# A change to a kernel

A Trainium2 kernel in raw Bass. Each change is traced through the code before it is run; then its result is given, and at the end why.

## The inputs

From the reference program:

~~~python
kernel_name = 'mk_decoder_preln_d2_seqx_r8_73dbb5'
~~~

The reference program's inputs, by name, type and shape:

~~~text
x: float32 [16, 56, 256]
ctx_2048: float32 [16, 1500, 256]
mask_BxSx4224_bf0: bool [16, 56, 528]
L0_attn_W_qkv: float32 [8192, 256]
L0_attn_W_z: float32 [4096, 256]
L0_attn_W_b: float32 [32, 256]
L0_attn_W_a: float32 [32, 256]
L0_attn_conv_w: float32 [8192, 4]
L0_attn_dt_bias: float32 [32]
L0_attn_A_log: float32 [32]
L0_attn_norm_w: float32 [128]
L0_attn_W_out: float32 [256, 4096]
L0_xattn_wq: float32 [256, 256]
L0_xattn_wk: float32 [256, 256]
L0_xattn_wv: float32 [256, 256]
L0_xattn_wo: float32 [256, 256]
L0_ffn_gate_w: float32 [8, 256]
L0_ffn_w1: float32 [8, 512, 256]
L0_ffn_w2: float32 [8, 256, 512]
L0_ffn_w3: float32 [8, 512, 256]
L1_attn_Wq: float32 [256, 256]
L1_attn_bq: float32 [256]
L1_attn_Wk: float32 [128, 256]
L1_attn_bk: float32 [128]
L1_attn_Wv: float32 [128, 256]
L1_attn_bv: float32 [128]
L1_attn_Wo: float32 [256, 256]
L1_attn_bo: float32 [256]
L1_attn_rand_matrix: float32 [8, 16]
L1_xattn_Wq: float32 [256, 2048]
L1_xattn_Wk: float32 [256, 512]
L1_xattn_Wv: float32 [256, 512]
L1_xattn_Wo: float32 [2048, 256]
L1_xattn_q_norm_w: float32 [128]
L1_xattn_k_norm_w: float32 [128]
L1_ffn_W_r: float32 [8, 256]
L1_ffn_b_r: float32 [8]
L1_ffn_W1: float32 [1024, 256]
L1_ffn_b1: float32 [1024]
L1_ffn_W2: float32 [256, 1024]
L1_ffn_b2: float32 [256]
L1_ffn_A1: float32 [8, 8, 256]
L1_ffn_B1: float32 [8, 1024, 8]
L1_ffn_A2: float32 [8, 8, 1024]
L1_ffn_B2: float32 [8, 256, 8]
~~~

## The kernel

This version passes the check below. Parts that the changes do not touch are left out, as marked.

~~~python
from collections import namedtuple
from contextlib import ExitStack
import numpy as np
import concourse.bass as bass
from concourse import mybir
F32 = mybir.dt.float32
F32R = mybir.dt.float32r
ALU = mybir.AluOpType
ACT = mybir.ActivationFunctionType
AX = mybir.AxisListType
BATCH, SEQ, HID = 16, 56, 256
PAIRS = BATCH // 2
PT = 2 * SEQ
# ... lines 14 to 27 left out
CTX, KT = 1500, 125
NKT = CTX // KT
# ... lines 30 to 37 left out
XH, XKV, XD = 16, 4, 128
# ... lines 39 to 41 left out
def sb(nc, ctx, name, shape, dt=F32):
    return ctx.enter_context(nc.sbuf_tensor(f"{name}_sb", list(shape), dt))
# ... lines 44 to 49 left out
def sems(nc, ctx, tag, names, pairs=""):
# ... lines 51 to 70 left out
def store_result(nc, k, out):
    with ExitStack() as ctx:
        s = sems(nc, ctx, "end", "stored")
        block = ctx.enter_context(nc.Block())
        @block.sync
        def _(sp):
            sp.dma_start(out.rearrange("(p q) d -> q p d", q=PT), k.x[:]).then_inc(s.stored, 16)
            sp.wait_ge(s.stored, 16)
def layernorm(nc, k, tag, loads):
    with ExitStack() as ctx:
# ... lines 81 to 125 left out
        def _(act):
            for b in (0, 2):
                act.wait_ge(s.turned, b + 1)
                nc.scalar.copy(k.xnT[:, b % CC, (b // CC) * HALF:(b // CC + 1) * HALF],
                               ps[:, b, 0:HALF]).then_inc(s.copied, 1)
def overlap_view(tensor, base, count, width):
    first = tensor[:, base, 0:width]
    return bass.AP(tensor=first.tensor, offset=first.offset, ap=[list(first.ap[0]), [1, count], [1, width]])
# ... lines 134 to 190 left out
def gdn_project(nc, k, t, grp, s, ctx):
# ... lines 192 to 214 left out
    def _(pe):
        def project(h, n, q):
# ... lines 217 to 242 left out
        def turn_values(h, n, tiles):
            for q in tiles:
# ... lines 245 to 253 left out
        for new, old, n in heads():
            for part in range(4):
                for e in range(2):
                    if new is not None:
                        project(new, n, 2 * part + e)
                    if old is not None and part == 0:
                        norms(old, n - 1, e)
                if old is not None:
                    if part < 2:
                        products(old, n - 1, (2 * part, 2 * part + 1))
                    else:
                        turn_values(old, n - 1, (2 * part - 4, 2 * part - 3))
    @block.scalar
    def _(act):
        for h in range(GK):
# ... lines 269 to 271 left out
            for q in range(8):
# ... lines 273 to 279 left out
                nc.scalar.copy(raw[:, tile, half * PAIRS:(half + 1) * PAIRS, KC - 1:],
# ... lines 281 to 284 left out
    def _(dve):
# ... lines 286 to 310 left out
        def values(h, n, tiles):
            dve.wait_ge(s.roots, 2 * n + 2)
            for q in tiles:
                dve.wait_ge(s.v_turned[h % 2], 4 * (grp * 2 + h // 2) + q + 1)
                nc.vector.tensor_tensor(k.v[:, h * VPK + q // 2, (q % 2) * HPAIRS:(q % 2 + 1) * HPAIRS, :],
                                        psv[0:PT, q % 2, :].rearrange("q (p d) -> q p d", p=HPAIRS),
                                        nk[:, (q % 2) * HPAIRS:(q % 2 + 1) * HPAIRS].unsqueeze(2)
                                        .broadcast_to([PT, HPAIRS, 128]), ALU.mult).then_inc(s.v_done, 1)
        nc.vector.memset(raw[:, :, :, 0:KC - 1], 0.0).then_inc(s.padded, 1)
        dve.wait_ge(s.padded, grp + 1)
        for new, old, n in heads():
            for part in range(4):
                if old is not None:
                    if part == 0:
                        norms(old, n - 1)
                    if part < 2:
                        mask(old, n - 1, (2 * part, 2 * part + 1))
                    else:
                        values(old, n - 1, (2 * part - 4, 2 * part - 3))
# ... lines 330 to 332 left out
    def _(pool):
        for new, old, n in heads():
            if old is not None:
# ... lines 336 to 338 left out
                nc.gpsimd.tensor_tensor(k.rnq[:, old, :], nsq[:, 1, :], k.minus_half[0:PT, 0:PAIRS],
# ... lines 340 to 476 left out
def gdn_output(nc, k, t, grp, s, ctx):
# ... lines 478 to 564 left out
    def _(act):
        for i in range(UNITS + 6):
            u = i
            if u < UNITS:
# ... lines 569 to 571 left out
                nc.scalar.copy(y[:, u % 3, :], ps[0:PT, Y[u % 2], :]).then_inc(s.y_ready, 1)
# ... lines 573 to 578 left out
            if 0 <= u < UNITS:
# ... lines 580 to 582 left out
                nc.scalar.copy(ogT[:, u % 2, :], ps[:, T, 0:4 * PT]).then_inc(s.ogT, 1)
# ... lines 584 to 644 left out
def gated_delta_rule(nc, k, t):
    with ExitStack() as ctx:
        k.beta = sb(nc, ctx, "beta", [PT, PAIRS, NV])
        k.logdecay = sb(nc, ctx, "logdecay", [PT, PAIRS, NV])
        k.after = sb(nc, ctx, "after", [PT, PT])
# ... lines 650 to 653 left out
        k.v = sb(nc, ctx, "values", [PT, GV, PAIRS, 128])
# ... lines 655 to 659 left out
        k.scratch_a = nc.dram_tensor("scratch_a", [2, 2, SYS, BLK, BLK], F32, kind="Internal").ap()
        k.scratch_t = nc.dram_tensor("scratch_t", [2, 2, SYS, BLK, BLK], F32, kind="Internal").ap()
# ... lines 662 to 675 left out
def context_projections(nc, k, t):
    with ExitStack() as ctx:
# ... lines 678 to 703 left out
        def evacuate(eng, n, copy, scaled):
            eng.wait_ge(s.product, n + 1)
            done = (s.even, s.odd)[n % 2]
            if n < 8:
# ... lines 708 to 710 left out
                else:
                    copy(dst, ps[:, n, 0:HALF]).then_inc(done, 1)
            else:
                copy(k.vnew[:, 2 * (n - 8):2 * (n - 8) + 2, :].rearrange("q b d -> q (b d)"),
                     ps[0:SEQ, n % 8, :]).then_inc(done, 1)
        @block.scalar
        def _(act):
            for n in range(0, 16, 2):
                evacuate(act, n, nc.scalar.copy, nc.scalar.mul)
# ... lines 720 to 723 left out
def context_softmax(nc, k, t):
    SLOTS = 4
    TURNS = BATCH // SLOTS
    KEYS = CTX + SEQ
    SPAN = KEYS // 4
    NT = NKT + 1
    LOW = 7
    with ExitStack() as ctx:
        kv = sb(nc, ctx, "cs_kv", [KT, SLOTS, NKT, HID])
# ... lines 733 to 735 left out
        prob = sb(nc, ctx, "cs_prob", [SEQ, KEYS])
        probn = sb(nc, ctx, "cs_probn", [SEQ, KEYS])
        pT = sb(nc, ctx, "cs_pT", [KT, NT, SEQ])
# ... lines 739 to 742 left out
        ps_t = pb(nc, ctx, "cs_ps_t", 2)
        ps_o = pb(nc, ctx, "cs_ps_o", 1)
        s = sems(nc, ctx, "cs", "scored negmax exped rtotal probn stored q_staged v_staged wo_in")
# ... lines 746 to 750 left out
        ROUNDS = NKT // 4
        def uses(b):
            return ROUNDS if isinstance(b, int) and b == 0 else (ROUNDS + 1) * b + ROUNDS - 1
        def steps(body, eng):
            for j in range(SLOTS):
                body(0, j, j == 0, False)
            with eng.Fori(0, TURNS - 2) as it:
# ... lines 758 to 762 left out
        def _(sp):
            sp.dma_start(k.wo[:], t["c_wo"]).then_inc(s.wo_in, 16)
            sp.wait_ge(s.wo_in, 16)
            with sp.Fori(0, TURNS) as it:
                for j in range(SLOTS):
                    sp.wait_ge(pv_done[j], it)
                    sp.dma_start(kv[:, j], t["context"][it * SLOTS + j].rearrange("(i q) d -> q i d", q=KT))\
                        .then_inc(ctx_in[j], 16)
        @block.tensor
        def _(pe):
            def turn_context(it, j, use, rounds):
                for r in rounds:
# ... lines 775 to 778 left out
                    for e in range(4):
                        last = nc.tensor.transpose(ps_t[:, c, e * KT:(e + 1) * KT],
                                                   kv[:, j, quad * 4 + e, c * 128:(c + 1) * 128],
                                                   k.ident[0:KT, 0:KT])
# ... lines 783 to 794 left out
            def turn_probs(b, use):
                pe.wait_ge(s.probn, b + 1)
                for bank in range(2):
                    pe.wait_ge(copied[bank], use)
                nc.tensor.nop(nofuse=True)
                for bank, tiles in ((0, range(LOW)), (1, range(LOW, NT))):
                    for i in tiles:
                        n = KT if i < NKT else SEQ
                        last = nc.tensor.transpose(ps_t[0:n, bank, (i - tiles[0]) * SEQ:(i - tiles[0] + 1) * SEQ],
                                                   probn[:, i * KT:i * KT + n], k.ident[0:SEQ, 0:SEQ])
                    last.then_inc(turned[bank], 1)
            def values(b, j, use, d):
                if d == 0:
                    for bank in range(2):
                        pe.wait_ge(copied[bank], use)
                    pe.wait_ge(s.stored, b)
                    pe.wait_ge(s.v_staged, b + 1)
                for i in range(NT):
                    n = KT if i < NKT else SEQ
                    v = kv[:, j, i, d * 128:(d + 1) * 128] if i < NKT else vslot[:, j % 2, d * 128:(d + 1) * 128]
                    last = nc.tensor.matmul(ps_o[:, 0, d * SEQ:(d + 1) * SEQ], v, pT[0:n, i, :],
                                            start=(i == 0), stop=(i == NT - 1))
                if d == CC - 1:
                    last.then_inc(pv_done[j], 1)
            def step(it, j, first, last_one):
# ... lines 820 to 827 left out
                if not first:
# ... lines 829 to 832 left out
                if not first:
                    use = use + 1
                    values(b - 1, slot, use, 0)
                if not last_one:
                    turn_context(nit, nslot, use, (0, 1))
                if not first:
                    values(b - 1, slot, use, 1)
                if not last_one:
                    turn_context(nit, nslot, use, range(2, 2 * ROUNDS))
            turn_context(0, 0, 0, range(2 * ROUNDS))
            steps(step, pe)
            use = uses(BATCH) - ROUNDS
            turn_probs(BATCH - 1, use)
            for d in range(CC):
                values(BATCH - 1, SLOTS - 1, use + 1, d)
        def copy_context(eng, copy, rounds, slot, use):
            for r in rounds:
                bank, quad = r % 2, r // 2
                eng.wait_ge(turned[bank], use + quad + 1)
                copy(kvT[:, slot, bank, quad * 500:(quad + 1) * 500], ps_t[:, bank, 0:500])\
                    .then_inc(copied[bank], 1)
        @block.scalar
        def _(act):
            def copy_probs(use):
                act.wait_ge(turned[0], use + 1)
                nc.scalar.copy(pT[:, 0:LOW, :], ps_t[0:KT, 0, 0:LOW * SEQ].rearrange("q (i n) -> q i n", n=SEQ))\
                    .then_inc(copied[0], 1)
                act.wait_ge(turned[1], use + 1)
                nc.scalar.copy(pT[:, LOW:NKT, :], ps_t[0:KT, 1, 0:(NKT - LOW) * SEQ]
                               .rearrange("q (i n) -> q i n", n=SEQ))
                nc.scalar.copy(pT[0:SEQ, NKT, :], ps_t[0:SEQ, 1, (NKT - LOW) * SEQ:(NT - LOW) * SEQ])\
                    .then_inc(copied[1], 1)
            def step(it, j, first, last_one):
                b = it * SLOTS + j
                use = uses(b)
                if not first:
                    copy_probs(use)
# ... lines 870 to 873 left out
                if not last_one:
                    copy_context(act, nc.scalar.copy, (2, 3, 5), (j + 1) % 2, use)
            copy_context(act, nc.scalar.copy, (0, 2, 4), 0, 0)
            steps(step, act)
            copy_probs(uses(BATCH) - ROUNDS)
        @block.vector
        def _(dve):
            def store(b, j, count):
                dve.wait_ge(pv_done[j], count)
                nc.vector.tensor_copy(k.oT[:, :, bass.ts(b, SEQ)],
                                      ps_o[:, 0, 0:CC * SEQ].rearrange("d (c n) -> d c n", c=CC)).then_inc(s.stored, 1)
            def step(it, j, first, last_one):
# ... lines 886 to 890 left out
                after = use if first else use + 1
# ... lines 892 to 896 left out
                if not first:
                    dve.wait_ge(turned[1], use + 1)
                nc.vector.tensor_scalar_mul(probn[:], prob[:], rtotal[:]).then_inc(s.probn, 1)
                if not first:
# ... lines 901 to 907 left out
        def _(pool):
# ... lines 909 to 912 left out
            def values(b, j, count):
                if count is not None:
                    pool.wait_ge(pv_done[(j - 2) % SLOTS], count)
                nc.gpsimd.tensor_copy(vslot[:, j % 2, :], k.vnew[:, b, :]).then_inc(s.v_staged, 1)
            for b in range(SLOTS):
                queries(b, b, b >= 2)
                values(b, b, 1 if b >= 2 else None)
            with pool.Fori(0, TURNS - 1) as it:
                for j in range(SLOTS):
                    b = (it + 1) * SLOTS + j
                    queries(b, j, True)
                    values(b, j, it + (2 if j >= 2 else 1))
# ... lines 925 to 946 left out
def context_attention(nc, k, t):
    with ExitStack() as ctx:
# ... lines 949 to 951 left out
        k.oT = sb(nc, ctx, "ca_oT", [128, CC, TOK])
# ... lines 953 to 955 left out
        add_projection(nc, k, "ca_out", k.wo, k.oT, CC)
def route(nc, k, tag, norm_tag, weight, bias, experts=8, loads=(), awaited=None,
          pool_work=None, act_work=None):
    N = PAIRS * experts
    with ExitStack() as ctx:
# ... lines 961 to 972 left out
        before = sb(nc, ctx, f"{tag}_before", [PT, N, experts])
        operands = [(w[:], weight), (earlier[:], k.t["earlier"])]
        if bias is not None:
            operands.append((brow[:], bias))
# ... lines 977 to 1073 left out
def swiglu_experts(nc, k, t, s):
    FT = F0 // 128
    W13 = CC * F0
    with ExitStack() as ctx:
# ... lines 1078 to 1125 left out
        def _(act):
            with act.Fori(0, E0 // 2) as i:
                for j in range(2):
                    e = i * 2 + j
                    for q in range(Q + 1):
# ... lines 1131 to 1137 left out
                        if q:
                            act.wait_ge(s.hidden, Q * e + q)
                            nc.scalar.copy(tile(hs[:, j, 0], q - 1), hid[:, (q - 1) % 2, :]).then_inc(s.high, 1)
# ... lines 1141 to 1173 left out
def routed_swiglu(nc, k, t):
    with ExitStack() as ctx:
# ... lines 1176 to 1185 left out
        first = ((k.xs[:, 0], k.xs[:, 1], k.xnT[:]), (k.ws[:, 0, 0, 0:W13], k.ws[:, 0, 1, 0:W13], k.raw[:, 0:W13]),
                 (k.ws[:, 0, 0, W13:], k.ws[:, 0, 1, W13:], k.raw[:, W13:]))
        def high_parts(act):
            for high, low, src in first:
                if src is first[1][2]:
                    act.wait_ge(s.raw_in, 16)
                nc.scalar.copy(high, src).then_inc(s.first_high, 1)
        def low_parts(pool):
            for n, (high, low, src) in enumerate(first):
# ... lines 1195 to 1202 left out
def feature_products(nc, k, t):
# ... lines 1204 to 1208 left out
    with ExitStack() as ctx:
# ... lines 1210 to 1267 left out
        def _(act):
            act.wait_ge(s.ssqm, 1)
            nc.scalar.activation(norm[:], ssqm[:], ACT.Sqrt).then_inc(s.norm, 1)
            for p in range(PAIRS):
# ... lines 1272 to 1274 left out
                nc.scalar.copy(rotT[:, p % 2, :], ps[:, p % 2, 0:3 * PT]).then_inc(s.copied, 1)
# ... lines 1276 to 1278 left out
        def _(dve):
# ... lines 1280 to 1285 left out
            for p in range(PAIRS):
# ... lines 1287 to 1289 left out
                nc.vector.tensor_tensor(k.vals[:, p, :], ps[0:PT, p, QKH * AD:], brow[:, QKH * AD:], ALU.add)\
# ... lines 1291 to 1320 left out
def feature_mix(nc, k, t):
    QN, KN = AH * AD, AHKV * AD
    with ExitStack() as ctx:
# ... lines 1324 to 1342 left out
        def _(dve):
            for p in range(PAIRS):
# ... lines 1345 to 1348 left out
                nc.vector.tensor_tensor(prod2[:], score[:, p % 2].unsqueeze(2).broadcast_to([PT, AH, AD, AHKV]),
                                        k.vals[:, p, :].rearrange("q (h d) -> q d h", d=AD).unsqueeze(1)
# ... lines 1351 to 1373 left out
        def _(act):
            for b in range(4):
                act.wait_ge(s.turned, b + 1)
                nc.scalar.mul(k.oT[:, b % CC, (b // CC) * HALF:(b // CC + 1) * HALF], ps[:, b, 0:HALF],
                              2.0 / AD).then_inc(s.copied, 1)
def feature_attention(nc, k, t):
    with ExitStack() as ctx:
        k.vals = sb(nc, ctx, "fa_vals", [PT, PAIRS, AHKV * AD])
        k.feat = sb(nc, ctx, "fa_feat", [PT, PAIRS * QKH, AD])
        k.oT = sb(nc, ctx, "fa_oT", [128, CC, TOK])
        k.bo = sb(nc, ctx, "fa_bo", [PT, HID])
        k.wo = sb(nc, ctx, "fa_wo", [128, CC, HID])
        k.scratch_f = nc.dram_tensor("scratch_f", [BATCH, AH, SEQ, AD], F32, kind="Internal").ap()
        feature_products(nc, k, t)
        feature_mix(nc, k, t)
        add_projection(nc, k, "fa_out", k.wo, k.oT, CC, bias=k.bo[:])
# ... lines 1390 to 1396 left out
def grouped_queries(nc, k, t, pre):
    QUADS = PAIRS * XKV
    with ExitStack() as ctx:
# ... lines 1400 to 1427 left out
        @block.tensor
        def _(pe):
            for u in range(QUADS + 2):
                if u < QUADS:
                    p, g = u // XKV, u % XKV
                    if u >= 4:
                        pe.wait_ge(s.normed, u - 3)
                    for c in range(CC):
                        last = nc.tensor.matmul(ps[0:PT, u % 4, :], k.xnT[:, c, p * PT:(p + 1) * PT],
                                                w[:, c, g * 512:(g + 1) * 512], start=(c == 0), stop=(c == CC - 1))
                    last.then_inc(s.product, 1)
                v = u - 2
                if v >= 0:
                    pe.wait_ge(s.normed, v + 1)
                    if v >= 2:
                        pe.wait_ge(s.copied, v - 1)
                    for h in range(4):
                        last = nc.tensor.transpose(pt[:, v % 2, h * PT:(h + 1) * PT],
                                                   qn[:, v % 2, h * 128:(h + 1) * 128], k.ident[0:PT, 0:PT])
                    last.then_inc(s.turned, 1)
        @block.scalar
        def _(act):
            act.wait_ge(s.weight, 1)
            for u in range(QUADS + 2):
                if u == QUADS // 4:
                    act.wait_ge(pre.w_in, 16)
                    nc.scalar.copy(k.wkv[:, 0], wraw[:]).then_inc(pre.w_high, 1)
                if u < QUADS:
                    act.wait_ge(s.product, u + 1)
                    if u >= 1:
                        act.wait_ge(s.ssq, u)
                    nc.scalar.square(sq[:], ps[0:PT, u % 4, :]).then_inc(s.squared, 1)
                v = u - 2
                if v >= 0:
                    p, g = v // XKV, v % XKV
                    act.wait_ge(s.turned, v + 1)
                    if p >= 2:
                        act.wait_ge(out[p % 2], 16 * (p // 2))
                    nc.scalar.mul(qT[:, p % 2, :, g * 4:(g + 1) * 4, :].rearrange("d j h n -> d h j n"),
                                  pt[:, v % 2, 0:4 * PT].rearrange("d (h j n) -> d h j n", h=4, j=2), nws[:]).then_inc(s.copied, 1)
        @block.gpsimd
        def _(pool):
            split_piece(nc, k, pool, pre, 0, 0)
            for u in range(QUADS):
                if u == QUADS // 2:
                    split_piece(nc, k, pool, pre, 1, 1)
                pool.wait_ge(s.mean, u + 1)
                if u >= 2:
                    pool.wait_ge(s.normed, u - 1)
                nc.gpsimd.tensor_tensor(rms[:, u % 2, :], mean[:, u % 2, :], k.minus_half[0:PT, 0:4], ALU.pow)\
                    .then_inc(s.rms, 1)
        @block.vector
        def _(dve):
            nc.vector.scalar_tensor_tensor(out=nws[:], in0=nw[:, 0:1], scalar=float(XD) ** -0.5, in1=nw[:, 1:2],
                                           op0=ALU.mult, op1=ALU.mult).then_inc(s.weight, 1)
            for u in range(QUADS):
                if u == QUADS // 2:
                    dve.wait_ge(pre.w_high, 1)
                    nc.vector.tensor_tensor(k.wkv[:, 1], wraw[:], k.wkv[:, 0], ALU.subtract).then_inc(pre.w_split, 1)
                dve.wait_ge(s.squared, u + 1)
                if u >= 2:
                    dve.wait_ge(s.mean, u - 1)
                nc.vector.tensor_reduce(ssq[:, u % 2, :], quad(sq[:]), AX.X, ALU.add).then_inc(s.ssq, 1)
                dve.wait_ge(s.ssq, u + 1)
                if u >= 2:
                    dve.wait_ge(s.rms, u - 1)
                nc.vector.tensor_scalar(mean[:, u % 2, :], ssq[:, u % 2, :], 1.0 / XD, 1e-6, ALU.mult, ALU.add)\
                    .then_inc(s.mean, 1)
                dve.wait_ge(s.rms, u + 1)
                if u >= 2:
                    dve.wait_ge(s.turned, u - 1)
                nc.vector.tensor_tensor(quad(qn[:, u % 2, :]), quad(ps[0:PT, u % 4, :]),
                                        rms[:, u % 2, :].unsqueeze(2).broadcast_to([PT, 4, 128]), ALU.mult)\
# ... lines 1501 to 1508 stand in the diff
    with ExitStack() as ctx:
        wo = sb(nc, ctx, "gx_wo", [128, XH, HID])
        wkv, piece = k.wkv, k.piece
        kT = sb(nc, ctx, "gx_kT", [128, 2, XKV, CTX])
        val = sb(nc, ctx, "gx_val", [KT, 2, NKT, XKV * XD])
        qT = sb(nc, ctx, "gx_qT", [128, 2, XH, SEQ])
        oT = sb(nc, ctx, "gx_oT", [128, XH, PT])
        ksq = sb(nc, ctx, "gx_ksq", [KT, 512])
        kssq = sb(nc, ctx, "gx_kssq", [KT, 4])
        kmean = sb(nc, ctx, "gx_kmean", [KT, 4])
# ... lines 1519 to 1525 stand in the diff
        ps_s = pb(nc, ctx, "gx_ps_s", 3)
        ps_t = pb(nc, ctx, "gx_ps_t", 2)
        ps_k = pb(nc, ctx, "gx_ps_k", 1)
        ps_v = pb(nc, ctx, "gx_ps_v", 1)
        ps_o = pb(nc, ctx, "gx_ps_o", 1)
        s = sems(nc, ctx, "gx", "scored negmax exped rtotal probn pv stored projected added "
                 "k_ps v_ps k_sq k_ssq k_mean k_rms k_normed v_copied wo_in", pairs="q_in")
        turned = [sem(nc, ctx, f"gx_turned{j}") for j in range(2)]
        copied = [sem(nc, ctx, f"gx_copied{j}") for j in range(2)]
        block = ctx.enter_context(nc.Block())
        quad = lambda x: x.rearrange("q (v n) -> q v n", v=4)
        TURNS = 2 * NKT + 2 * HP * ROUNDS
        LACKING = ((ROUNDS + 1) // 2, ROUNDS // 2)
        def plan(first, last):
            tasks, n = [], 0
            def turn(kind, e, x):
                nonlocal n
                tasks.append((kind, e, x, n % 2, n // 2))
# ... lines 1544 to 1549 stand in the diff
                    tasks.append(("split", e, tile // QT, None, None))
            if first:
# ... lines 1552 to 1595 stand in the diff
                for kind, e, n, bank, uses in tasks:
                    if isinstance(uses, tuple):
                        uses = [before[b] + uses[b] for b in range(2)]
                    elif uses is not None:
                        uses = before[bank] + uses
                    task(i, kind, e, n, bank, uses)
            run(0, plan(True, False))
            with eng.Fori(0, PAIRS - 2) as i:
                run(i + 1, plan(False, False))
            run(PAIRS - 1, plan(False, True))
            run(PAIRS, ending(), [x + NKT // 2 for x in LACKING])
        def dve_copies(r):
            return r == ROUNDS - 1
        def key_tile(i, e, tile):
            j = e // HP
            return (j + 1) % 2, NKT * (2 * i + j + 1) + tile
        @block.sync
        def _(sp):
            def load(n):
                sp.wait_ge(pre.split, 2 * n)
                sp.dma_start(k.raw[:], t["x_ctxT"][n]).then_inc(pre.raw_in, 16)
            def load_q(i, j, used):
                if used is not None:
                    sp.wait_ge(s.scored, used)
                sp.dma_start(qT[:, j], k.scratch_q[i, :, j]).then_inc(s.q_in[j], 16)
            load(2)
            load_q(0, 0, None)
            sp.dma_start(wo[:], t["x_wo"]).then_inc(s.wo_in, 16)
            for n in range(3, PIECES + 2):
                load(n)
            def pair(i, first, last):
                load_q(i, 1, None if first else 2 * HP * i)
                for q in range(PIECES + 2, PIECES + 3 if last else 3 * PIECES + 2):
                    load(2 * PIECES * i + q)
                    if q == 2 * PIECES + 2:
                        load_q(i + 1, 0, 2 * HP * i + HP)
            pair(0, True, False)
            with sp.Fori(0, PAIRS - 2) as i:
                pair(i + 1, False, False)
            pair(PAIRS - 1, False, True)
        @block.tensor
        def _(pe):
            def make_keys(slot, count, tile, pieces):
                if tile % QT == 0:
                    pe.wait_ge(pre.split, 2 * pieces)
                pe.wait_ge(s.k_normed, count)
                product(ps_k, slot, tile, 0).then_inc(s.k_ps, 1)
            def make_values(slot, count, tile):
                pe.wait_ge(s.v_copied, count)
                product(ps_v, slot, tile, XKV * XD).then_inc(s.v_ps, 1)
            def product(psum, slot, tile, w0):
                lo = tile % QT * KT
                terms = [(c, a, b) for c in range(CC) for a, b in SPLIT_TERMS]
                for c, a, b in terms:
                    last = nc.tensor.matmul(psum[0:KT, 0, :], piece[:, slot, a, c, lo:lo + KT],
                                            wkv[:, b, c, w0:w0 + 512], start=((c, a, b) == terms[0]),
                                            stop=((c, a, b) == terms[-1]))
                return last
            def turn_keys(tile, count, bank, use):
                pe.wait_ge(s.k_normed, count + 1)
                pe.wait_ge(copied[bank], use)
                for g in range(XKV):
                    last = nc.tensor.transpose(ps_t[:, bank, g * KT:(g + 1) * KT],
                                               kn[:, tile % 2, g * 128:(g + 1) * 128], k.ident[0:KT, 0:KT])
                last.then_inc(turned[bank], 1)
            def task(i, kind, e, n, bank, use):
                j, h = e // HP % 2, e % HP
                step = 2 * HP * i + e
                if kind == "scores":
                    if h == 0:
                        pe.wait_ge(s.q_in[j], 16 * i + 16)
                        pe.wait_ge(s.v_copied, NKT * (2 * i + j + 1))
                        for b in range(2):
                            pe.wait_ge(copied[b], use[b])
                    pe.wait_ge(s.exped, step)
                    for b in range(NKS):
                        last = nc.tensor.matmul(ps_s[0:PT, b, 0:KS], qT[:, j, 2 * h:2 * h + 2, :],
                                                kT[:, j, h // 2, b * KS:(b + 1) * KS], start=True, stop=True)
                    last.then_inc(s.scored, 1)
                elif kind == "turn_keys":
                    slot, count = key_tile(i, e, n)
                    turn_keys(n, count, bank, use)
                elif kind == "make_keys":
                    slot, count = key_tile(i, e, n)
                    pn = PIECES * (j + 1) + n // QT
                    make_keys(pn % 2, count, n, 2 * PIECES * i + pn + 1)
                elif kind == "make_values":
                    slot, count = key_tile(i, e, n)
                    make_values((PIECES * (j + 1) + n // QT) % 2, count, n)
                elif kind == "turn_probs":
                    if n == 0:
                        pe.wait_ge(s.probn, step + 1)
                    pe.wait_ge(copied[bank], use)
                    for x in range(QT):
                        last = nc.tensor.transpose(ps_t[0:KT, bank, x * PT:(x + 1) * PT],
                                                   prob[:, e % 2, (n * QT + x) * KT:(n * QT + x + 1) * KT],
# ... lines 1692 to 1698 stand in the diff
                        if x == 0:
                            pe.wait_ge(copied[bank], use[bank] - 1)
# ... lines 1701 to 1712 stand in the diff
                    last.then_inc(s.projected, 1)
            for tile in range(NKT):
                make_keys(tile // QT % 2, tile, tile, tile // QT + 1)
                make_values(tile // QT % 2, tile, tile)
                if tile:
                    turn_keys(tile - 1, tile - 1, (tile - 1) % 2, (tile - 1) // 2)
            turn_keys(NKT - 1, NKT - 1, (NKT - 1) % 2, (NKT - 1) // 2)
            pairs(pe, task)
        def copy_keys(eng, copy, slot, tile, bank, use):
# ... lines 1722 to 1730 stand in the diff
            def square(count):
                act.wait_ge(s.k_ps, count + 1)
                act.wait_ge(s.k_ssq, count)
                nc.scalar.square(ksq[:], ps_k[0:KT, 0, :]).then_inc(s.k_sq, 1)
            def copy_values(slot, tile, count):
                act.wait_ge(s.v_ps, count + 1)
                nc.scalar.copy(val[:, slot, tile, :], ps_v[0:KT, 0, :]).then_inc(s.v_copied, 1)
            def task(i, kind, e, n, bank, use):
                j, h = e // HP % 2, e % HP
                step = 2 * HP * i + e
                if kind == "exp":
                    act.wait_ge(s.negmax, step + 1)
                    nc.scalar.activation(prob[:, e % 2, :].rearrange("q (b n) -> q b n", b=NKS), ps_s[0:PT, :, 0:KS],
                                         ACT.Exp, bias=negmax[:, e % 2:e % 2 + 1],
                                         accum_out=total[:, e % 2:e % 2 + 1]).then_inc(s.exped, 1)
                elif kind == "square_keys":
                    square(key_tile(i, e, n)[1])
                elif kind == "make_values":
                    slot, count = key_tile(i, e, n)
                    copy_values(slot, n, count)
# ... lines 1751 to 1763 stand in the diff
                if tile and (tile - 1) % 2 == 0:
                    copy_keys(act, nc.scalar.copy, 0, tile - 1, 0, (tile - 1) // 2)
            pairs(act, task)
        @block.gpsimd
        def _(pool):
            def root(count):
                pool.wait_ge(s.k_mean, count + 1)
                nc.gpsimd.tensor_tensor(krms[:], kmean[:], k.minus_half[0:KT, 0:4], ALU.pow).then_inc(s.k_rms, 1)
            def task(i, kind, e, n, bank, use):
                if kind == "scale_keys":
                    root(key_tile(i, e, n)[1])
                elif kind == "split":
                    split(2 * PIECES * i + PIECES * (e // HP + 1) + n + 2, (e // HP + 1 + n) % 2)
            def split(n, slot):
                pool.wait_ge(s.v_ps, QT * (n - 1))
                split_piece(nc, k, pool, pre, n, slot)
            for tile in range(NKT):
                root(tile)
                if tile % QT == QT - 1:
                    split(tile // QT + 2, tile // QT % 2)
            pairs(pool, task)
        @block.vector
        def _(dve):
            def sum_keys(count):
                dve.wait_ge(s.k_sq, count + 1)
                nc.vector.tensor_reduce(kssq[:], quad(ksq[:]), AX.X, ALU.add).then_inc(s.k_ssq, 1)
                dve.wait_ge(s.k_ssq, count + 1)
                nc.vector.tensor_scalar(kmean[:], kssq[:], 1.0 / XD, 1e-6, ALU.mult, ALU.add).then_inc(s.k_mean, 1)
            def scale_keys(count, tile):
                dve.wait_ge(s.k_rms, count + 1)
                nc.vector.tensor_tensor(quad(kn[:, tile % 2, :]), quad(ps_k[0:KT, 0, :]),
                                        krms[:].unsqueeze(2).broadcast_to([KT, 4, 128]), ALU.mult)\
                    .then_inc(s.k_normed, 1)
            def task(i, kind, e, n, bank, use):
                j, h = e // HP % 2, e % HP
                step = 2 * HP * i + e
                if kind == "scores":
                    dve.wait_ge(s.scored, step + 1)
                    nc.vector.tensor_reduce(negmax[:, e % 2:e % 2 + 1], ps_s[0:PT, :, 0:KS], AX.XY, ALU.max,
                                            negate=True).then_inc(s.negmax, 1)
                elif kind == "sum_keys":
                    sum_keys(key_tile(i, e, n)[1])
                elif kind == "scale_keys":
                    scale_keys(key_tile(i, e, n)[1], n)
                elif kind == "norm":
                    dve.wait_ge(s.exped, step + 1)
                    nc.vector.reciprocal(rtotal[:, e % 2:e % 2 + 1], total[:, e % 2:e % 2 + 1]).then_inc(s.rtotal, 1)
                    dve.wait_ge(s.rtotal, step + 1)
# ... lines 1812 to 1818 stand in the diff
                        .then_inc(s.added, 1)
            for tile in range(NKT):
                sum_keys(tile)
                scale_keys(tile, tile)
                if tile and (tile - 1) % 2 == 1:
                    copy_keys(dve, nc.vector.tensor_copy, 0, tile - 1, 1, (tile - 1) // 2)
            copy_keys(dve, nc.vector.tensor_copy, 0, NKT - 1, 1, (NKT - 1) // 2)
            pairs(dve, task)
def grouped_attention(nc, k, t):
    k.scratch_q = nc.dram_tensor("scratch_q", [PAIRS, 128, 2, XH, SEQ], F32, kind="Internal").ap()
    with ExitStack() as ctx:
        k.wkv = sb(nc, ctx, "ga_wkv", [128, 2, CC, 2 * XKV * XD], F32R)
        k.raw = sb(nc, ctx, "ga_raw", [128, CC, KS])
        k.piece = sb(nc, ctx, "ga_piece", [128, 2, 2, CC, KS], F32R)
        pre = sems(nc, ctx, "ga", "raw_in split w_in w_high w_split")
        grouped_queries(nc, k, t, pre)
        grouped_softmax(nc, k, t, pre)
def lora_slots(nc, k, a1):
    ER = E1 * R1
    with ExitStack() as ctx:
        chosen = sb(nc, ctx, "ls_chosen", [PT, 2, PAIRS, E1])
        z = sb(nc, ctx, "ls_z", [PT, 2, PAIRS, 128])
        ps = pb(nc, ctx, "ls_ps", 1)
        pt = pb(nc, ctx, "ls_pt", 4)
        s = sems(nc, ctx, "ls", "product onehot chosen weight scaled zeroed masked turned copied low summed")
        block = ctx.enter_context(nc.Block())
        psv = ps[0:PT, 0, :].rearrange("q (p n) -> q p n", p=PAIRS)
        @block.gpsimd
        def _(pool):
            nc.gpsimd.memset(z[:], 0.0).then_inc(s.zeroed, 1)
        @block.tensor
        def _(pe):
            for p in range(PAIRS):
                for c in range(CC):
                    last = nc.tensor.matmul(psv[:, p, :], k.xnT[:, c, p * PT:(p + 1) * PT], a1[:, c, :],
                                            start=(c == 0), stop=(c == CC - 1))
            last.then_inc(s.product, 1)
            for m in range(2):
                for half in range(2):
                    pe.wait_ge(s.masked, (m + 1) * PAIRS)
                    for e in range(HPAIRS):
                        last = nc.tensor.transpose(pt[:, 2 * m + half, e * PT:(e + 1) * PT],
                                                   z[:, m, half * HPAIRS + e, :], k.ident[0:PT, 0:PT])
                    last.then_inc(s.turned, 1)
        @block.scalar
        def _(act):
            for n in range(4):
                act.wait_ge(s.turned, n + 1)
                nc.scalar.copy(k.zs[:, 0, n // 2, (n % 2) * HALF:(n % 2 + 1) * HALF], pt[:, n, 0:HALF])\
                    .then_inc(s.copied, 1)
        @block.vector
        def _(dve):
            for m in range(2):
                nc.vector.tensor_scalar(k.onehot[:, m], k.rank[:], float(m), None, ALU.is_equal).then_inc(s.onehot, 1)
                dve.wait_ge(s.onehot, m + 1)
                nc.vector.tensor_tensor(chosen[:, m], k.onehot[:, m], k.prob[:], ALU.mult).then_inc(s.chosen, 1)
                dve.wait_ge(s.chosen, m + 1)
                nc.vector.tensor_reduce(k.wchoice[:, m, :], chosen[:, m], AX.X, ALU.add).then_inc(s.weight, 1)
                nc.vector.tensor_scalar_mul(k.onehotw[:, m], chosen[:, m], LSCALE).then_inc(s.scaled, 1)
            dve.wait_ge(s.weight, 2)
            nc.vector.tensor_tensor(k.wsum[:], k.wchoice[:, 0, :], k.wchoice[:, 1, :], ALU.add).then_inc(s.summed, 1)
            dve.wait_ge(s.product, 1)
            dve.wait_ge(s.zeroed, 1)
            for m in range(2):
                for p in range(PAIRS):
                    nc.vector.scalar_tensor_tensor(out=z[:, m, p, 0:ER].rearrange("q (e r) -> q e r", r=R1),
                                                   in0=psv[:, p, :].rearrange("q (e r) -> q e r", r=R1), scalar=LSCALE,
                                                   in1=k.onehot[:, m, p, :].unsqueeze(2).broadcast_to([PT, E1, R1]),
                                                   op0=ALU.mult, op1=ALU.mult).then_inc(s.masked, 1)
            for n in range(4):
                dve.wait_ge(s.copied, n + 1)
                cols = slice((n % 2) * HALF, (n % 2 + 1) * HALF)
                nc.vector.tensor_tensor(k.zs[:, 1, n // 2, cols], pt[:, n, 0:HALF], k.zs[:, 0, n // 2, cols],
                                        ALU.subtract).then_inc(s.low, 1)
def lora_mlp(nc, k, w1s, b1xs, b1, w2a2, b2x, b2):
    FT = F1 // 128
    ER = E1 * R1
    with ExitStack() as ctx:
# ... lines 1897 to 1910 left out
        def _(pe):
            for n in range(N):
# ... lines 1913 to 1919 left out
                for x, (weight, values) in enumerate(terms):
                    last = nc.tensor.matmul(up[:, n % 4, 0:HALF], weight, values, start=(x == 0),
# ... lines 1922 to 1945 left out
        def _(act):
# ... lines 1947 to 1951 left out
            for half in range(2):
                act.wait_ge(s.turned, half + 1)
                nc.scalar.copy(z2T[:, half * HALF:(half + 1) * HALF], pt[:, half, 0:HALF]).then_inc(s.copied, 1)
# ... lines 1955 to 1981 left out
def routed_lora(nc, k, t):
    with ExitStack() as ctx:
# ... lines 1984 to 2006 left out
        def high_parts(act):
            for parts, src in to_split:
                if src is w1:
                    act.wait_ge(s.loaded, 16 * len(operands))
                nc.scalar.copy(parts[:, 0], src[:]).then_inc(s.high, 1)
# ... lines 2012 to 2037 left out
def lay_out(**inputs):
# ... lines 2039 to 2049 left out
    for h in range(NK):
# ... lines 2051 to 2053 left out
        per_head.append(np.concatenate([mats.reshape(128, -1), taps.reshape(128, -1)], axis=1))
# ... lines 2055 to 2105 left out
def kernel(**inputs):
# ... lines 2107 to 2110 left out
    t = {n: nc.dram_tensor(n, v.shape, mybir.dt.from_np(v.dtype), kind="ExternalInput").ap()
         for n, v in arrays.items()}
    out = nc.dram_tensor("out", (TOK, HID), F32, kind="ExternalOutput").ap()
# ... lines 2114 to 2116 left out
~~~

## The check

Each version is built for the chip and then run in the instruction-level simulator with its race detector on. The run must end, and the outputs must be finite and agree with the reference within bounds. A version can fail by a data race, a semaphore race, a deadlock, NaN or inf, wrong values, a read of memory that it has not written, or a refusal by the build. The simulator fills memory that was never written with NaN and refuses most reads of bytes that still belong to an earlier tile.

## Change 1, to the kernel above

~~~diff
--- before.py
+++ after.py
@@ -1501,8 +1501,8 @@
                     .then_inc(s.normed, 1)
 def grouped_softmax(nc, k, t, pre):
     HP = XH // 2
-    TILES = [2, 1] * (HP // 2)
-    FIRST = [sum(TILES[:h]) for h in range(HP + 1)]
+    KEYS = [range(0, 1), range(1, 3), range(3, 4), range(4, 6), range(6, 7), range(7, 9), range(9, 11), range(11, 12)]
+    VALUES = [range(0, 1), range(1, 3), range(3, 4), range(4, 6), range(6, 7), range(7, 9), range(9, 10), range(10, 12)]
     QT = 4
     PIECES = NKT // QT
     ROUNDS = NKT // QT
@@ -1519,7 +1519,7 @@
         krms = sb(nc, ctx, "gx_krms", [KT, 4])
         kn = sb(nc, ctx, "gx_kn", [KT, 2, 512])
         prob = sb(nc, ctx, "gx_prob", [PT, 2, CTX])
-        pT = sb(nc, ctx, "gx_pT", [KT, NKT, PT])
+        pT = sb(nc, ctx, "gx_pT", [KT, NKT, 2, PT])
         negmax = sb(nc, ctx, "gx_negmax", [PT, 2])
         total = sb(nc, ctx, "gx_total", [PT, 2])
         rtotal = sb(nc, ctx, "gx_rtotal", [PT, 2])
@@ -1544,6 +1544,9 @@
                 n += 1
             def values(e):
                 tasks.append(("values", e, 0, (n - 1) % 2, ((n + 1) // 2, n // 2)))
+            def make_keys(e, tile):
+                for kind in ("make_keys", "square_keys", "sum_keys", "scale_keys"):
+                    tasks.append((kind, e, tile, None, None))
             def make_values(e, tile):
                 tasks.append(("make_values", e, tile, None, None))
                 if tile % QT == QT - 1 and not (last and tile // QT > 0):
@@ -1552,44 +1555,41 @@
                 n = ROUNDS
             for e in range(2 * HP):
                 j, h = e // HP % 2, e % HP
-                tiles = [] if last and j == 1 else list(range(FIRST[h], FIRST[h + 1]))
+                making = not (last and j == 1)
+                old = e or not first
+                keys, vals = (list(KEYS[h]), list(VALUES[h])) if making else ([], [])
                 tasks.append(("scores", e, 0, None, ((n + 1) // 2, n // 2)))
-                if tiles and h:
-                    for tile in range(FIRST[h - 1], FIRST[h]):
+                if making and h:
+                    for tile in KEYS[h - 1]:
                         turn("turn_keys", e, tile)
-                if e or not first:
+                if old:
                     for r in range(ROUNDS - 1):
                         turn("turn_probs", e - 1, r)
                 tasks.append(("exp", e, 0, None, None))
-                if tiles:
-                    tasks.append(("make_keys", e, tiles[0], None, None))
-                    tasks.append(("square_keys", e, tiles[0], None, None))
-                if e or not first:
+                if keys:
+                    make_keys(e, keys[0])
+                if old:
                     turn("turn_probs", e - 1, ROUNDS - 1)
-                if tiles:
-                    tasks.append(("sum_keys", e, tiles[0], None, None))
                 tasks.append(("norm", e, 0, None, None))
-                if tiles:
-                    tasks.append(("scale_keys", e, tiles[0], None, None))
-                if tiles and h:
-                    make_values(e, tiles[0])
-                if e or not first:
-                    values(e - 1)
-                if tiles and not h:
-                    make_values(e, tiles[0])
+                if vals and h:
+                    make_values(e, vals[0])
+                if old and e % 2 == 0:
+                    values(e - 2)
+                if vals and not h:
+                    make_values(e, vals[0])
                 if e == 0 and not first:
                     tasks.append(("project", -1, 0, None, None))
-                for tile in tiles[1:]:
-                    for kind in ("make_keys", "square_keys", "sum_keys", "scale_keys"):
-                        tasks.append((kind, e, tile, None, None))
+                for tile in keys[1:]:
+                    make_keys(e, tile)
+                for tile in vals[1:]:
                     make_values(e, tile)
-                if tiles and h == HP - 1:
-                    for tile in tiles:
+                if making and h == HP - 1:
+                    for tile in keys:
                         turn("turn_keys", e, tile)
             return tasks
         def ending():
             tasks = [("turn_probs", -1, r, r % 2, r // 2) for r in range(ROUNDS)]
-            return tasks + [("values", -1, 0, (ROUNDS - 1) % 2, ((ROUNDS + 1) // 2, ROUNDS // 2)), ("project", -1, 0, None, None)]
+            return tasks + [("values", -2, 0, (ROUNDS - 1) % 2, ((ROUNDS + 1) // 2, ROUNDS // 2)), ("project", -1, 0, None, None)]
         def pairs(eng, task):
             def run(i, tasks, lacking=LACKING):
                 before = [TURNS // 2 * i + (NKT // 2 - x) for x in lacking]
@@ -1692,7 +1692,7 @@
                                                    k.ident[0:PT, 0:PT])
                     last.then_inc(turned[bank], 1)
                 elif kind == "values":
-                    pe.wait_ge(s.stored, step)
+                    pe.wait_ge(s.stored, step // 2)
                     if e == 0:
                         pe.wait_ge(s.added, i)
                     for x in range(NKT):
@@ -1701,12 +1701,12 @@
                             pe.wait_ge(copied[1 - bank], use[1 - bank])
                         if x == (ROUNDS - 1) * QT:
                             pe.wait_ge(copied[bank], use[bank])
-                        last = nc.tensor.matmul(ps_o[:, 0, 0:PT], val[:, j, x, h // 2 * 128:(h // 2 + 1) * 128],
-                                                pT[:, x, :], start=(x == 0), stop=(x == NKT - 1))
+                        last = nc.tensor.matmul(ps_o[:, 0, 0:2 * PT], val[:, j, x, h // 2 * 128:(h // 2 + 1) * 128],
+                                                pT[:, x, :, :], start=(x == 0), stop=(x == NKT - 1))
                     last.then_inc(s.pv, 1)
                 elif kind == "project":
                     pe.wait_ge(s.wo_in, 16)
-                    pe.wait_ge(s.stored, 2 * HP * i)
+                    pe.wait_ge(s.stored, HP * i)
                     for x in range(XH):
                         last = nc.tensor.matmul(ps_o[0:PT, 0, 0:HID], oT[:, x, :], wo[:, x, :],
                                                 start=(x == 0), stop=(x == XH - 1))
@@ -1722,9 +1722,9 @@
             eng.wait_ge(turned[bank], use + 1)
             copy(kT[:, slot, :, tile * KT:(tile + 1) * KT],
                  ps_t[:, bank, 0:XKV * KT].rearrange("d (g n) -> d g n", g=XKV)).then_inc(copied[bank], 1)
-        def copy_probs(eng, copy, r, bank, use):
+        def copy_probs(eng, copy, e, r, bank, use):
             eng.wait_ge(turned[bank], use + 1)
-            copy(pT[:, r * QT:(r + 1) * QT, :].rearrange("q x n -> q (x n)"), ps_t[0:KT, bank, 0:QT * PT])\
+            copy(pT[:, r * QT:(r + 1) * QT, e % 2, :], ps_t[0:KT, bank, 0:QT * PT].rearrange("q (x n) -> q x n", n=PT))\
                 .then_inc(copied[bank], 1)
         @block.scalar
         def _(act):
@@ -1751,13 +1751,13 @@
                 elif kind == "turn_keys":
                     copy_keys(act, nc.scalar.copy, key_tile(i, e, n)[0], n, bank, use)
                 elif kind == "turn_probs" and not dve_copies(n):
-                    copy_probs(act, nc.scalar.copy, n, bank, use)
+                    copy_probs(act, nc.scalar.copy, e, n, bank, use)
                 elif kind == "values":
-                    act.wait_ge(s.pv, step + 1)
+                    act.wait_ge(s.pv, step // 2 + 1)
                     if e == 0:
                         act.wait_ge(s.projected, i)
-                    nc.scalar.copy(oT[:, 2 * h:2 * h + 2, j * SEQ:(j + 1) * SEQ],
-                                   ps_o[:, 0, 0:PT].rearrange("d (h n) -> d h n", h=2)).then_inc(s.stored, 1)
+                    nc.scalar.copy(oT[:, 2 * h:2 * h + 4, j * SEQ:(j + 1) * SEQ],
+                                   ps_o[:, 0, 0:2 * PT].rearrange("d (h n) -> d h n", h=4)).then_inc(s.stored, 1)
             for tile in range(NKT):
                 square(tile)
                 copy_values(0, tile, tile)
@@ -1812,7 +1812,7 @@
                     nc.vector.tensor_scalar_mul(prob[:, e % 2, :], prob[:, e % 2, :],
                                                 rtotal[:, e % 2:e % 2 + 1]).then_inc(s.probn, 1)
                 elif kind == "turn_probs" and dve_copies(n):
-                    copy_probs(dve, nc.vector.tensor_copy, n, bank, use)
+                    copy_probs(dve, nc.vector.tensor_copy, e, n, bank, use)
                 elif kind == "project":
                     dve.wait_ge(s.projected, i)
                     nc.vector.tensor_tensor(k.x[:, i - 1, :], k.x[:, i - 1, :], ps_o[0:PT, 0, 0:HID], ALU.add)\
~~~

### Trace

1. Inventory, in diff order.
- `TILES`/`FIRST` become the tables `KEYS` and `VALUES`.
- `pT` grows to `[KT, NKT, 2, PT]`.
- A plan helper `make_keys` emits four tasks together.
- The plan body is rewritten: `values(e - 2)` on even e only, and key and value tiles follow separate tables.
- `ending()` uses -2.
- PE values waits `s.stored` at `step // 2`, and its matmul is 2*PT wide into `ps_o`. Project waits `HP * i`.
- `copy_probs` takes e and writes `pT[..., e % 2, :]`.
- ACT stores four heads of `oT` and waits `s.pv` at `step // 2 + 1`.
- The DVE call passes e.

2. Constants: HP = 8, NKT = 12, QT = 4, ROUNDS = 3, PT = 112, TURNS = 24 + 48 = 72. KEYS is 0 | 1,2 | 3 | 4,5 | 6 | 7,8 | 9,10 | 11. VALUES is the same, except that h=6 has only 9 and h=7 has 10,11. Both cover 0..11 once, in order, so every `count` in `key_tile` still advances by one.

3. Space. `pT` goes from 12*112*4 = 5376 to 10752 bytes. Per partition in this section: wo 16384, kT 48000, val 49152, qT 7168, oT 7168, ksq 2048, kn 4096, prob 12000, pT 10752, small ones 72. That is 156840. Outside it: wkv 16384, raw 4000, piece 16000, giving 193224. With x 8192, xnT 7168 and ident about 512 the sum is 209096, against about 208 KiB. About 3.7 KB remains for persistent tensors whose allocations are left out; the printed uses (`minus_half` read at 4 to 8 columns) are small. No overflow is shown, though the margin is thin.

4. Bank counts. Do the turn counts still add up? For each j, h=1..7 turn KEYS[h-1] and h=7 also turns tile 11: 12. Probs make 3*16 = 48 a pair, so 72. First pair: n starts at 3, before = (4, 5). n=3 is bank 1 with use 5+1 = 6, and n=4 is bank 0 with use 4+2 = 6; the prologue made six turns per bank. Pair 1 starts at 40 and 41, equal to 36+4 and 36+5. The last pair lacks 12 turns: 252+4+30 = 286 and 252+5+30 = 287, which the ending's 288-2 and 288-1 match.

5. `pT` overwrite. At even step E, `turn_probs(E-1)` fills slot 1, then `values(E-2)` reads both slots. Slot 0 is next written from step E+1's transposes. Those copies wait on `turned`, incremented by PE after the values matmuls; the Trainium skill's TensorE page says matmuls start and complete in program order. Slot 1 is rewritten in step E+2, later still. The WAR hazard closes. At e=0, -1 % 2 = 1, the right slot.

6. `pT` read. Does PE wait for slot 0's copies? Slot 0 was copied in step E-1. Step E's three prob turns use both banks, and each transpose waits `copied[bank]` at its use, which covers every earlier copy of that bank. Slot 1 round 0 is covered by `use[bank] - 1` at x=0, round 1 by the wait on `copied[1 - bank]`, round 2 by the wait at x=8. Round 2 comes from DVE, but its increment cannot swap with ACT's, because each turn waits for the preceding copy of its bank. The first values, at e=2 of pair 0, finds both slots written.

7. `ps_o` and `oT`. The values write 224 fp32 columns, inside one 512-column bank. Calls: pair 0 makes 7, each next pair 8, the ending 1: 7+56+1 = 64. PE waits stored 0,1,...; e=-2 in pair 1 gives step 14, wait 7, and project then waits 8. The ending waits 63 for its values and 64 for project. `values(0)` of pair i runs at e=2, after project at e=0, and waits `added >= i`; ACT waits `projected >= i` before rewriting oT. For h=6 the heads are 12:16, in range. Steps e and e+1 share `h // 2`, hence one value head. The layout (slot, head, n) flattens to four heads of 56, matching `oT`.

8. `val` slots. At e=8, `values(6)` reads slot 0 and `make_values` tile 0 writes slot 0. The task order puts values first when h is 0, and ACT's copy needs `v_ps`, posted by PE after those matmuls. At e=0 the same holds for slot 1. At even h>0 the values read slot j while tiles go to the other one. No overlap is left.

9. `kn` slots. Tile t overwrites t-2. At h=6, tile 9 overwrites 7, turned at the start of h=6. At h=7, tile 11 overwrites 9, turned at that step's start. At h=5, tile 8 overwrites 6, turned at that start. DVE's write follows k_ps -> k_sq -> k_mean -> k_rms, and the k_ps matmul sits behind the transpose on PE. Closed.

10. Pieces. `make_values` has no split wait of its own, so keys must lead. They do: tile 10's values at h=7 follow key 10 at h=6, and keys 4 and 8 precede their values. The pool reuses a piece after `v_ps` for its last tile, hence after its keys as well. Splits fall at h=2, 5, 7. SP's `load_q(i+1, 0)` wants 16i+8 scores, present by e=7, before the split of piece 6i+9 at e=13. No starvation.

11. Deadlock through the moved sum/scale. DVE now runs scores, sum, scale, prob copy round 2, norm. PE runs scores, turns, rounds 0 and 1, make_keys, round 2. ACT runs copies, exp, square. Square needs k_ps, which PE issues before round 2, and exp needs only negmax from DVE's first task. PE's `make_keys` needs only the preceding tile normed. Between ACT and PE, make_values and values stand in the same order in both branches. No cycle appears.

12. Legality. `pT[:, x, :, :]` is a contiguous 224-column moving operand; the copies read fp32 PSUM and write a strided SBUF view with dim 0 as partitions. `step // 2` is now applied to a loop expression inside `Fori`; the printed lines show multiplication and addition on it but no division, so builder support stays unseen.

13. Weighing. The riskiest access is the slot 0 read of `pT` across a step; the per-bank `pe.wait_ge(copied[bank], use)` before each transpose closes it, with PE order closing the overwrite. Residual doubts are the division on a register expression and the roughly 4 KB margin. The forecast is a pass.

Verdict before the run: it passes the check (chance of passing: 85 in 100).

### Result

The version passed the check. It also gave the right result on a Trainium2 chip.

## Why change 1 passed

A near version failed with a data race:

~~~text
RaceCondition: Single-core race (core 0)
WRITE(gx_val_sb) without proper synchronization with prior op READ(gx_val_sb) which is PE instruction #6348, but this WRITE is only synchronized with PE instructions through #6347.
Prior Instruction I-9785 :  PE Matmult wait:S[gx_copied1]>=24 out=[dt.float32@gx_ps_o_set:[[512, 128], [1, 224]]] in=[dt.float32@gx_pT_sb_set:[[2688, 125], [1, 224]], dt.float32@gx_val_sb_set+384:[[12288, 125], [1, 128]]] start_tensor_calc=True stop_tensor_calc=False tile_size=(128, 128) tile_position=(0, 0) 
[cut]
~~~

From that version to this one:

~~~diff
--- before.py
+++ after.py
@@ -1572,8 +1572,10 @@
                     turn("turn_probs", e - 1, ROUNDS - 1)
                 tasks.append(("norm", e, 0, None, None))
-                if vals:
+                if vals and h:
                     make_values(e, vals[0])
                 if old and e % 2 == 0:
                     values(e - 2)
+                if vals and not h:
+                    make_values(e, vals[0])
                 if e == 0 and not first:
                     tasks.append(("project", -1, 0, None, None))
~~~

The place most easily broken is the `val` slot hand-over at `h == 0`. At e=8 of pair 0, `values(6)` reads `val` slot 0, while `make_values` for tile 0 has j=1 and, by `key_tile`, writes slot (1+1)%2 = 0. At e=0 of a later pair the same happens with slot 1.

The split into `if vals and h:` before and `if vals and not h:` after `values(e - 2)` keeps it right. PE issues the value matmuls first and the tile product second. ACT's copy waits on `s.v_ps`, which that product increments. The skill's TensorE page says matmuls start and complete in program order, so the wait covers the reads.

The near version used plain `if vals:`, so the product came before the reads and `v_ps` could not cover them. The message fits: the write to `gx_val_sb` is ordered only through PE #6347, likely that product, and not with #6348. That matmul reads offset +384 (slot 0, tile 0, value head 3, so h=6), starts accumulation and waits `gx_copied1` >= 24. The plan gives n=39 there and use 5+19 = 24, which points to e=8 of pair 0. The message does not name the writer; it is likely `copy_values`.

The trace in hindsight. The forecast was right. Step 8 decided it: it put `values(6)` and the slot 0 write side by side and closed them with task order and `v_ps`. The counts of banks, calls and bytes recompute as written, 209096 bytes included.

Step 11 has one false phrase: "PE's `make_keys` needs only the preceding tile normed". The code also waits `pre.split` at `2 * pieces` when `tile % QT == 0`; step 10 covers that supply.

The result settles step 12's doubt about `step // 2` on a loop expression, and step 3's partial space sum, which rested on left-out allocations.

To carry over. When reads of a double-buffered slot are deferred by a step, check at each slot switch that they are still issued before the matmul whose semaphore releases the overwriting copy.
